# A change to a kernel

A Trainium2 kernel in Tile for eight cores. Each change is traced through the code before it is run; then its result is given, and at the end why.

## The inputs

From the reference program:

~~~python
kernel_name = 'mk_adj_preln_d2_adj_r2_505a44'
~~~

The reference program's inputs, by name, type and shape, before any split over the cores:

~~~text
x: bfloat16 [4096, 256]
adj: bfloat16 [4096, 4096]
L0_gnn_weight: bfloat16 [256, 256]
L0_gnn_bias: bfloat16 [256]
L0_gnn_node_w: bfloat16 [256, 1]
L0_gnn_edge_w: bfloat16 [256, 256]
L1_gnn_W: bfloat16 [256, 256]
~~~

## The kernel

This version passes the check below.

~~~python
import concourse.bass as bass
from concourse import mybir
BF = mybir.dt.bfloat16
F = mybir.dt.float32
ACT = mybir.ActivationFunctionType
OP = mybir.AluOpType
AX = mybir.AxisListType
NEG_BIG = -9000000000000000.0
EPS = 1e-10
CLIP = 1.0 - 1e-07
G8 = [list(range(8))]
def input_shard_spec():
    c = ("core_a", "core_b", "hbm")
    return {"x": (c, None), "adj": (c, None)}
class Order:
    def __init__(self, t0, engines):
        self.free = {e: t0 for e in engines}
        self.ev = {}
        self.ch = []
        self.n = 0
        self.now = t0
        self.log = []
    def add(self, gen, prio=0, at=0.0):
        self.ch.append([gen, prio, at, None, self.n])
        self.n += 1
    def done(self, key, extra=0.0):
        self.ev[key] = self.now + extra
    def run(self):
        live = list(self.ch)
        self.ch = []
        while live:
            best = None
            for c in list(live):
                while c[3] is None or (len(c[3]) == 2 and c[3][1] in self.ev):
                    if c[3] is not None:
                        c[2] = max(c[2], self.ev[c[3][1]])
                    try:
                        self.now = c[2]
                        c[3] = next(c[0])
                    except StopIteration:
                        live.remove(c)
                        break
                else:
                    if len(c[3]) == 2:
                        continue
                    st = max(c[2], self.free[c[3][0]])
                    k = (max(st, c[2]), c[1], c[4])
                    if best is None or k[0] < best[0][0] - 0.25 or (k[0] < best[0][0] + 0.25 and (k[1], k[0], k[2]) < (best[0][1], best[0][0], best[0][2])):
                        best = (k, c)
                    continue
            if not live:
                break
            assert best is not None, [c[3] for c in live]
            c = best[1]
            e, cost, lat = c[3]
            end = best[0][0] + cost
            self.free[e] = end
            self.log.append((best[0][0], cost, e, c[0].__name__))
            c[2] = end + lat
            self.now = end + lat
            try:
                c[3] = next(c[0])
            except StopIteration:
                live.remove(c)
            live += self.ch
            self.ch = []
def kernel(tc, ins, outs):
    nc = tc.nc
    v, s, g, pe = nc.vector, nc.scalar, nc.gpsimd, nc.tensor
    x, adj = ins["x"], ins["adj"]
    out = outs[0]
    s.preload_act_table_set("natural_log_exp_and_others")
    with tc.sbuf_pool(name="sb", bufs=1) as sb, tc.sbuf_pool(name="ov", bufs=1) as ov, tc.sbuf_pool(name="wk", bufs=2) as wk, \
            tc.psum_pool(name="pse", bufs=2) as pse, tc.psum_pool(name="pst", bufs=2) as pst, \
            tc.psum_pool(name="pso", bufs=1) as pso, tc.psum_pool(name="psm", bufs=1) as psm, \
            tc.manual_schedule(engines={mybir.EngineType.Pool, mybir.EngineType.SP, mybir.EngineType.PE, mybir.EngineType.DVE, mybir.EngineType.Activation}):
        xs = sb.tile([128, 4, 256], BF, name="xs")
        xv = x[:, :].rearrange("(t p) d -> p t d", p=128)
        nc.sync.dma_start(out=xs[:, 0:1, :], in_=xv[:, 0:1, :])
        nc.sync.dma_start(out=xs[:, 1:4, :], in_=xv[:, 1:4, :])
        ew = sb.tile([128, 2, 256], BF, name="ew")
        s.dma_start(out=ew[:], in_=ins["L0_gnn_edge_w"][:, :].rearrange("(k p) d -> p k d", p=128))
        adjn = [ov.tile([128, 8, 4, 128], BF, name=f"adjn{t}", offset=8192 * t) for t in range(4)]
        adjT = sb.tile([128, 32, 512], BF, name="adjT")
        def load_adj(t, lo, hi):
            nc.sync.dma_start(out=adjn[t][:, :, lo:hi, :], in_=adj[t * 128:(t + 1) * 128, :].rearrange("p (r t q) -> p r t q", r=8, t=4)[:, :, lo:hi, :])
        load_adj(0, 0, 2)
        wn = sb.tile([128, 2, 257], BF, name="wn")
        s.dma_start(out=wn[:, :, 0:256], in_=ins["L0_gnn_weight"][:, :].rearrange("(k p) d -> p k d", p=128))
        with nc.allow_non_contiguous_dma(reason="one column"):
            s.dma_start(out=wn[:, :, 256:257], in_=ins["L0_gnn_node_w"][:, :].rearrange("(k p) d -> p k d", p=128))
        load_adj(0, 2, 4)
        w1 = sb.tile([128, 2, 256], BF, name="w1")
        bias_b = sb.tile([128, 256], BF, name="bias_b")
        ident = sb.tile([128, 128], BF, name="ident")
        v.memset(ident[:], 0.0)
        g.affine_select(out=ident[:], in_=ident[:], pattern=[[-1, 128]], compare_op=OP.not_equal, fill=1.0, base=0, channel_multiplier=1)
        identf = sb.tile([128, 128], F, name="identf")
        onesf = sb.tile([128, 128], F, name="onesf")
        v.memset(onesf[:], 1.0)
        epsl = sb.tile([128, 1], F, name="epsl")
        v.memset(epsl[:], 1e-5)
        nln2 = sb.tile([128, 1], F, name="nln2")
        v.memset(nln2[:], -LN2)
        big = sb.tile([128, 1], F, name="big")
        v.memset(big[:], -NEG_BIG)
        pln2 = sb.tile([128, 1], F, name="pln2")
        v.memset(pln2[:], LN2)
        g.tensor_copy(identf[:], ident[:])
        xb = sb.tile([128, 4, 256], F, name="xb")
        x1 = xb
        h = sb.tile([128, 4, 256], BF, name="h")
        hT = sb.tile([128, 2, 4, 128], BF, name="hT")
        HT = sb.tile([128, 4, 2, 128], BF, name="HT")
        HTa = sb.tile([128, 8, 4, 2, 128], BF, name="HTa")
        S = sb.tile([128, 4, 256], BF, name="S")
        Sa = sb.tile([128, 8, 4, 256], BF, name="Sa")
        lg = sb.tile([128, 4], F, name="lg")
        lga = sb.tile([128, 8, 4], F, name="lga")
        Y = sb.tile([128, 4, 259], BF, name="Y")
        Ya = ov.tile([128, 8, 4, 260], BF, name="Ya", offset=0)
        h2T = sb.tile([128, 2, 512], BF, name="h2T")
        v.memset(Y[:, :, 258:259], 1.0)
        natt = sb.tile([128, 4], F, name="natt")
        scr = sb.tile([128, 2], BF, name="scr")
        ob = sb.tile([128, 4, 256], BF, name="ob")
        oa = HTa[:].rearrange("p r t k q -> p r t (k q)")
        od = Order(9.4, "PDAGMS")
        od.free["M"] = 14.8
        for key, at in {"x0": 10.9, "x1": 11.6, "x2": 11.6, "x3": 11.6, "adj0a": 15.3, "adj0b": 16.9, "ew": 12.3, "wn": 15.0}.items():
            od.ev[key] = at
        bias, em, mx, nm, sm, P, PT, sc, ops, mps, h2s, hps = {}, {}, {}, {}, {}, {}, {}, {}, {}, {}, {}, {}
        def W(key):
            return ("w", key)
        def start(t):
            yield W(f"x{t}")
            st = wk.tile([128, 6], F, name="st", bufs=4)
            mv = wk.tile([128, 2], F, name="mv", bufs=4)
            rl = wk.tile([128, 1], F, name="rl_a", bufs=4)
            rr = wk.tile([128, 1], F, name="rr_a", bufs=4)
            xc = wk.tile([128, 256], BF, name="xc", bufs=4)
            yield ("D", .34, .1)
            v.bn_stats(out=st[:], in_=xs[:, t, :])
            yield ("D", .07, .1)
            v.bn_aggr(out=mv[:], in_=st[:])
            yield ("A", .19, .1)
            s.activation(out=rl[:], in_=mv[:, 1:2], func=ACT.Ln, bias=epsl[:])
            yield ("D", .20, .1)
            v.tensor_scalar(out=xc[:], in0=xs[:, t, :], scalar1=mv[:, 0:1], scalar2=0.0, op0=OP.subtract, op1=OP.max)
            yield ("A", .09, .2)
            s.activation(out=rr[:], in_=rl[:], func=ACT.Exp, scale=-0.5)
            yield ("D", .20, .2)
            v.tensor_scalar(out=h[:, t, :], in0=xc[:], scalar1=rr[:], scalar2=None, op0=OP.mult)
            if t >= 2:
                yield W(f"hTe{t - 2}")
            yield ("P", .21, .2)
            tp = pst.tile([128, 8, 128], BF, name="pt")
            for k in range(2):
                pe.transpose(tp[:, k, :], h[:, t, k * 128:(k + 1) * 128], ident[:])
            yield ("D", .20, .2)
            v.tensor_copy(hT[:, :, t, :], tp[:, 0:2, :])
            od.done(f"hTe{t}")
            yield W("ew")
            if t >= 2:
                yield W(f"HT{t - 2}")
            yield ("P", .43, .2)
            hp = pse.tile([128, 2, 512], F, name="e")
            for m in range(2):
                for k in range(2):
                    pe.matmul(hp[:, m, 0:128], lhsT=ew[:, k, m * 128:(m + 1) * 128], rhs=hT[:, k, t, :], start=(k == 0), stop=(k == 1))
            yield ("A", .26, .2)
            s.copy(HT[:, t, :, :], hp[:, :, 0:128])
            od.done(f"HT{t}")
        def sup(t2):
            yield W("wn")
            yield W("HT3" if t2 else "HT2")
            yield W(f"hTe{2 * t2 + 1}")
            yield ("P", .86, .2)
            sp = pse.tile([128, 2, 512], F, name="e")
            for j in range(2):
                for k in range(2):
                    pe.matmul(sp[:, j, 0:257], lhsT=hT[:, k, 2 * t2 + j, :], rhs=wn[:, k, :], start=(k == 0), stop=(k == 1))
            yield ("A", .45, .1)
            s.copy(S[:, 2 * t2:2 * t2 + 2, :], sp[:, :, 0:256])
            yield ("D", .07, .2)
            v.tensor_copy(lg[:, 2 * t2:2 * t2 + 2], sp[:, :, 256])
            od.done(f"S{t2}")
        cc0 = tc.collective(replica_groups=G8, shared_outs=[HTa[:], Sa[:], lga[:]], sems=7)
        c0 = cc0.__enter__()
        def sends():
            for t in range(4):
                yield W(f"HT{t}")
                yield ("G", .05, .3)
                n = c0.remote_dma_broadcast_einops(HTa[:, :, t, :, :].rearrange("p r k q -> p r (k q)"), HT[:, t, :, :].rearrange("p k q -> p (k q)"),
                                                   remote_sem=c0.sems[t], repeat="R p f -> S p R f")
                c0.wait_inc(c0.sems[t], n, acquire=[HTa[:, :, t, :, :]])
                yield ("M", 1.46, 0)
                od.done(f"HTa{t}", .5)
            yield ("G", .2, 0)
            for lo in (0, 2):
                g.tensor_copy(adjn[1][:, 0, lo, 0:2], HT[:, 3, 0, 0:2])
                load_adj(1, lo, lo + 2)
                yield ("M", 1.6, 0)
                od.done("adj1b" if lo else "adj1a", 1.9)
            for lo in (0, 2):
                g.tensor_copy(adjn[2][:, 0, lo, 0:2], HT[:, 3, 0, 0:2])
                load_adj(2, lo, lo + 2)
                yield ("M", 1.6, 0)
                od.done("adj2b" if lo else "adj2a", 1.9)
            yield W("S1")
            yield ("G", .2, 0)
            g.tensor_copy(scr[:], S[:, 3, 0:2])
            for t in range(2):
                yield ("G", .05, .3)
                n = c0.remote_dma_broadcast_einops(Sa[:, :, 2 * t:2 * t + 2, :].rearrange("p r t d -> p r (t d)"), S[:, 2 * t:2 * t + 2, :].rearrange("p t d -> p (t d)"),
                                                   remote_sem=c0.sems[4 + t], repeat="R p f -> S p R f")
                c0.wait_inc(c0.sems[4 + t], n, acquire=[Sa[:, :, 2 * t:2 * t + 2, :]])
                yield ("M", 2.92, 0)
                od.done(f"Sa{t}", .5)
            yield ("G", .05, .3)
            n = c0.remote_dma_broadcast_einops(lga[:], lg[:], remote_sem=c0.sems[6], repeat="R p f -> S p R f")
            c0.wait_inc(c0.sems[6], n, acquire=[lga[:]])
            od.done("sent")
            cc0.__exit__(None, None, None)
            yield ("M", .05, 0)
            od.done("lga", .5)
        def gate(dst, src):
            g.tensor_copy(dst, src)
        def loads():
            yield W("sent")
            yield ("G", .1, 0)
            gate(bias_b[:, 0:2], S[:, 3, 0:2])
            gate(w1[:, 0, 0:2], S[:, 3, 0:2])
            yield ("M", .4, 0)
            s_ = nc.sync
            s_.dma_start(out=bias_b[:], in_=ins["L0_gnn_bias"][:].rearrange("(o d) -> o d", o=1).to_broadcast([128, 256]))
            s_.dma_start(out=w1[:], in_=ins["L1_gnn_W"][:, :].rearrange("(k p) d -> p k d", p=128))
            od.done("bias_b", 2.0)
            for n in (-3, 2, 3, 0, 1):
                if n < 0:
                    yield ("G", .1, 0)
                    gate(adjn[3][:, 0, 0, 0:2], S[:, 3, 0:2])
                    yield ("M", 3.2, 0)
                    load_adj(3, 0, 4)
                    od.done("adj3a", 2.0)
                    od.done("adj3b", 2.0)
                else:
                    yield ("M", 3.8, 0)
                    nc.sync.dma_start_transpose(out=adjT[:, :, n * 128:(n + 1) * 128], in_=adj[n * 128:(n + 1) * 128, :])
                    od.done(f"adjT{n}", 2.0)
            od.done("adjT", 2.0)
        def masks(t):
            if t == 0:
                yield W("hTe3")
            if t >= 2:
                yield W(f"ttr{t - 2}.3")
            bias[t] = wk.tile([128, 4, 8, 128], BF, name="bias")
            for c in range(4):
                yield W(f"adj{t}{'ab'[c // 2]}")
                if t == 0 or (t > 1 and c < 2):
                    yield ("D", .34, 0)
                    v.tensor_scalar(out=bias[t][:, c, :, :], in0=adjn[t][:, :, c, :], scalar1=0.0, scalar2=-NEG_BIG, op0=OP.is_le, op1=OP.mult)
                else:
                    yield ("A", 1.04, .1)
                    s.activation(out=bias[t][:, c, :, :], in_=adjn[t][:, :, c, :], func=ACT.Relu, scale=-1e30, bias=big[:])
                od.done(f"mask{t}.{c}")
        def resid():
            yield W("bias_b")
            for t in range(4):
                yield ("G", .62, 0)
                g.tensor_tensor(out=xb[:, t, :], in0=xs[:, t, :], in1=bias_b[:], op=OP.add)
                od.done(f"xb{t}")
        def nodes():
            yield W("lga")
            lm = sb.tile([128, 1], F, name="lm")
            yield ("D", .1, .2)
            v.tensor_reduce(out=lm[:], in_=lga[:].rearrange("p r t -> p (r t)"), op=OP.max, axis=AX.X)
            yield ("P", .1, .2)
            mp = psm.tile([128, 512], F, name="m")
            pe.transpose(mp[0:1, 0:128], lm[:], identf[:])
            yield ("D", .15, .2)
            lm1 = sb.tile([1, 1], F, name="lm1")
            v.tensor_reduce(out=lm1[:], in_=mp[0:1, 0:128], op=OP.max, axis=AX.X, negate=True)
            yield ("P", .1, .2)
            mp2 = psm.tile([128, 512], F, name="m")
            pe.matmul(mp2[:, 0:1], lhsT=onesf[0:1, :], rhs=lm1[:], start=True, stop=True)
            yield ("D", .07, .2)
            nlm = sb.tile([128, 1], F, name="nlm")
            v.tensor_copy(nlm[:], mp2[:, 0:1])
            le = sb.tile([128, 32], F, name="le")
            les = sb.tile([128, 1], F, name="les")
            yield ("A", .2, .1)
            s.activation(out=le[:], in_=lga[:].rearrange("p r t -> p (r t)"), func=ACT.Exp, bias=nlm[:], accum_out=les[:])
            yield ("A", .1, .2)
            s.activation(out=natt[:], in_=lg[:], func=ACT.Exp, bias=nlm[:])
            yield ("P", .1, .2)
            mp3 = psm.tile([128, 512], F, name="m")
            pe.matmul(mp3[:, 0:1], lhsT=onesf[:], rhs=les[:], start=True, stop=True)
            yield ("D", .07, .1)
            rls = sb.tile([128, 1], F, name="rls")
            v.reciprocal(rls[:], mp3[:, 0:1])
            od.done("y-1")
            yield ("D", .07, .1)
            v.tensor_scalar(out=natt[:], in0=natt[:], scalar1=rls[:], scalar2=None, op0=OP.mult)
            od.done("natt")
        def score(t, c):
            q = 4 * t + c
            yield W(f"HTa{c}")
            yield W(f"HT{t}")
            if q < 2:
                yield W(f"S{q}")
            if q > 0:
                yield W(f"sc{q - 1}!")
            if q >= 2:
                yield W(f"ttr{(q - 2) // 4}.{(q - 2) % 4}")
            if q % 2 == 0 and q >= 6:
                yield W(f"ex{(q // 2 - 3) // 2}.{(q // 2 - 3) % 2}")
            yield ("P", 1.05, .2)
            od.done(f"sc{q}!")
            if c == 0:
                mx[t] = wk.tile([128, 4], F, name="mx")
            if c % 2 == 0:
                em[t, c // 2] = wk.tile([128, 2, 1024], F, name="em", bufs=3)
            ep = pse.tile([128, 2, 512], F, name="e")
            for k in range(2):
                for hf in range(2):
                    pe.matmul(ep[:, hf, :], lhsT=HT[:, t, k, :], rhs=HTa[:, hf * 4:(hf + 1) * 4, c, k, :], start=(k == 0), stop=(k == 1))
            yield W(f"mask{t}.{c}")
            yield ("D", 1.14, .1)
            v.tensor_tensor_reduce(out=em[t, c // 2][:, c % 2, :], in0=ep[:].rearrange("p a b -> p (a b)"), in1=bias[t][:, c, :, :].rearrange("p a b -> p (a b)"),
                                   scale=1.0, scalar=-3e38, op0=OP.subtract, op1=OP.max, accum_out=mx[t][:, c:c + 1])
            od.done(f"ttr{t}.{c}")
            if c == 3:
                nm[t] = wk.tile([128, 1], F, name="nm")
                yield ("D", .07, .2)
                v.tensor_reduce(out=nm[t][:], in_=mx[t][:], op=OP.max, axis=AX.X, negate=True)
                od.done(f"nm{t}")
        def expo(t):
            yield W(f"nm{t}")
            sm[t] = wk.tile([128, 2], F, name="sm")
            for hf in range(2):
                n = 2 * t + hf - 3
                if n >= 0:
                    yield W(f"fl{n // 2}.{(n % 2) * 2 + 1}")
                yield ("A", 1.85, .2)
                P[t, hf] = wk.tile([128, 2, 1024], BF, name="P", bufs=3)
                s.activation(out=P[t, hf][:], in_=em[t, hf][:], func=ACT.Exp, bias=nm[t][:], accum_out=sm[t][:, hf:hf + 1])
                od.done(f"ex{t}.{hf}")
            yield W("natt")
            yield ("D", .07, .1)
            sc[t] = wk.tile([128, 1], F, name="sc")
            v.tensor_tensor(out=sc[t][:], in0=sm[t][:, 0:1], in1=sm[t][:, 1:2], op=OP.add)
            yield ("D", .07, .1)
            v.reciprocal(sc[t][:], sc[t][:])
            yield ("D", .07, .1)
            v.tensor_tensor(out=sc[t][:], in0=sc[t][:], in1=natt[:, t:t + 1], op=OP.mult)
            od.done(f"sc{t}")
        def turn(t, c):
            q = 4 * t + c
            yield W(f"ex{t}.{c // 2}")
            p = P[t, c // 2][:, c % 2, :].rearrange("p (r q) -> p r q", q=128)
            if t <= 1:
                yield ("D", .6, .2)
                v.tensor_tensor(out=p, in0=p, in1=adjn[t][:, :, c, :], op=OP.mult)
            if q >= 2:
                yield W(f"pt{(q - 2) // 4}.{(q - 2) % 4}")
            if q % 2 == 0 and q >= 6:
                n = q // 2 - 3
                yield W(f"pv{n // 2}.{(n % 2) * 2 + 1}")
            yield ("P", .55, .2)
            if c % 2 == 0:
                PT[t, c // 2] = wk.tile([128, 16, 128], BF, name="PT", bufs=3)
            tp = pst.tile([128, 8, 128], BF, name="pt")
            for r in range(8):
                pe.transpose(tp[:, r, :], P[t, c // 2][:, c % 2, r * 128:(r + 1) * 128], ident[:])
            od.done(f"fl{t}.{c}")
            dst = PT[t, c // 2][:, (c % 2) * 8:(c % 2 + 1) * 8, :]
            if t <= 1:
                yield ("A", .95, .2)
                s.copy(dst, tp[:])
            else:
                yield W(f"adjT{t}")
                yield ("D", .6, .2)
                v.tensor_tensor(out=dst, in0=tp[:], in1=adjT[:].rearrange("p (r t) i -> p t r i", t=4)[:, c, :, t * 128:(t + 1) * 128], op=OP.mult)
            od.done(f"pt{t}.{c}")
        def attend(t):
            if t > 0:
                yield W(f"o{t - 1}")
            for c in range(4):
                yield W(f"pt{t}.{c}")
                yield W(f"Sa{c // 2}")
                yield ("P", 1.06, .2)
                if c == 0:
                    ops[t] = pso.tile([128, 512], F, name="o")
                for r in range(8):
                    pe.matmul(ops[t][:, 0:256], lhsT=PT[t, c // 2][:, (c % 2) * 8 + r, :], rhs=Sa[:, r, c, :], start=(c == 0 and r == 0), stop=(c == 3 and r == 7))
                od.done(f"pv{t}.{c}")
        def chain(t):
            yield W(f"pv{t}.3")
            yield W(f"sc{t}")
            yield W(f"xb{t}")
            yield ("D", .35, .1)
            v.scalar_tensor_tensor(out=x1[:, t, :], in0=ops[t][:, 0:256], scalar=sc[t][:], in1=xb[:, t, :], op0=OP.mult, op1=OP.add)
            od.done(f"o{t}")
            st = wk.tile([128, 6], F, name="st", bufs=4)
            mv2 = wk.tile([128, 2], F, name="mv", bufs=4)
            yield ("D", .34, .1)
            v.bn_stats(out=st[:], in_=x1[:, t, :])
            yield ("D", .07, .2)
            v.bn_aggr(out=mv2[:], in_=st[:])
            rl = wk.tile([128, 1], F, name="rl_b")
            rr = wk.tile([128, 1], F, name="rr_b")
            yield ("A", .2, .1)
            s.activation(out=rl[:], in_=mv2[:, 1:2], func=ACT.Ln, bias=epsl[:])
            xc = wk.tile([128, 256], F, name="xc2")
            yield ("D", .2, .1)
            v.tensor_scalar(out=xc[:], in0=x1[:, t, :], scalar1=mv2[:, 0:1], scalar2=0.0, op0=OP.subtract, op1=OP.max)
            yield ("A", .1, .2)
            s.activation(out=rr[:], in_=rl[:], func=ACT.Exp, scale=-0.5)
            h2 = h2s[t] = wk.tile([128, 256], BF, name="h2")
            yield ("D", .2, .2)
            v.tensor_scalar(out=h2[:], in0=xc[:], scalar1=rr[:], scalar2=None, op0=OP.mult)
            od.done(f"h2.{t}")
            junk = wk.tile([128, 256], F, name="junk")
            n2 = wk.tile([128, 1], F, name="n2")
            yield W(f"y{t - 1}")
            yield ("P", .2, .2)
            mp = mps[t] = psm.tile([128, 512], F, name="m")
            tp = mp[:, 256:512].bitcast(BF).rearrange("p (k q) -> p k q", q=128)
            for k in range(2):
                pe.transpose(tp[:, k, :], h2[:, k * 128:(k + 1) * 128], ident[:])
            yield ("A", .4, .1)
            s.activation(out=junk[:], in_=h2[:], func=ACT.Square, accum_out=n2[:])
            yield ("D", .2, .2)
            v.tensor_copy(h2T[:, :, t * 128:(t + 1) * 128], tp[:, 0:2, :])
            yield ("P", .3, .2)
            for k in range(2):
                pe.matmul(mp[:, 0:256], lhsT=h2T[:, k, t * 128:(t + 1) * 128], rhs=w1[:, k, :], start=(k == 0), stop=(k == 1))
            yield ("D", .07, .2)
            v.tensor_scalar(out=n2[:], in0=n2[:], scalar1=EPS * EPS, scalar2=None, op0=OP.max)
            m2 = wk.tile([128, 1], F, name="m2")
            junk2 = wk.tile([128, 256], F, name="junk2")
            yield ("A", .45, .1)
            s.activation(out=junk2[:], in_=mp[:, 0:256], func=ACT.Square, accum_out=m2[:])
            l2 = wk.tile([128, 1], F, name="l2")
            yield ("A", .19, .1)
            s.activation(out=l2[:], in_=n2[:], func=ACT.Ln, scale=4.0)
            nn = wk.tile([128, 2], F, name="nn")
            yield ("D", .07, .1)
            v.tensor_scalar(out=m2[:], in0=m2[:], scalar1=EPS * EPS, scalar2=None, op0=OP.max)
            yield ("A", .1, .05)
            s.activation(out=nn[:, 0:1], in_=l2[:], func=ACT.Exp, scale=0.5, bias=nln2[:])
            l3 = wk.tile([128, 1], F, name="l3")
            yield ("A", .19, .0)
            s.activation(out=l3[:], in_=m2[:], func=ACT.Ln, scale=4.0)
            pm = wk.tile([128, 2], F, name="pm")
            yield ("D", .07, .1)
            v.tensor_scalar(out=pm[:, 1:2], in0=nn[:, 0:1], scalar1=CLIP, scalar2=1.0, op0=OP.min, op1=OP.add)
            yield ("A", .1, .05)
            s.activation(out=nn[:, 1:2], in_=l2[:], func=ACT.Exp, scale=-0.5, bias=pln2[:])
            yield ("D", .07, .1)
            v.tensor_scalar(out=pm[:, 0:1], in0=pm[:, 1:2], scalar1=-1.0, scalar2=2.0, op0=OP.mult, op1=OP.add)
            mn = wk.tile([128, 1], F, name="mn")
            yield ("A", .1, .05)
            s.activation(out=mn[:], in_=l3[:], func=ACT.Exp, scale=0.5, bias=nln2[:])
            rm = wk.tile([128, 1], F, name="rm")
            yield ("A", .1, .05)
            s.activation(out=rm[:], in_=l3[:], func=ACT.Exp, scale=-0.5, bias=pln2[:])
            lpm = wk.tile([128, 2], F, name="lpm")
            yield ("A", .1, .2)
            s.activation(out=lpm[:], in_=pm[:], func=ACT.Ln)
            nz = wk.tile([128, 1], F, name="nz")
            yield ("D", .07, .0)
            v.tensor_scalar(out=nz[:], in0=mn[:], scalar1=EPS, scalar2=0.5, op0=OP.is_gt, op1=OP.mult)
            ga = wk.tile([128, 1], F, name="ga")
            yield ("D", .07, .2)
            v.tensor_scalar(out=ga[:], in0=lpm[:, 1:2], scalar1=lpm[:, 0:1], scalar2=nn[:, 1:2], op0=OP.subtract, op1=OP.mult)
            E = wk.tile([128, 2], F, name="E")
            yield ("A", .1, .2)
            s.activation(out=E[:, 0:1], in_=mn[:], func=ACT.Exp, scale=ga[:])
            rz = wk.tile([128, 1], F, name="rz")
            yield ("D", .07, .0)
            v.tensor_tensor(out=rz[:], in0=rm[:], in1=nz[:], op=OP.mult)
            yield ("D", .07, .1)
            v.reciprocal(E[:, 1:2], E[:, 0:1])
            cf = wk.tile([128, 1], F, name="cf")
            yield ("D", .07, .0)
            v.tensor_scalar(out=cf[:], in0=E[:, 0:1], scalar1=E[:, 1:2], scalar2=rz[:], op0=OP.subtract, op1=OP.mult)
            ch = wk.tile([128, 1], F, name="ch")
            yield ("D", .07, .1)
            v.tensor_scalar(out=ch[:], in0=E[:, 0:1], scalar1=E[:, 1:2], scalar2=-2.0, op0=OP.add, op1=OP.add)
            yield ("D", .35, .0)
            v.tensor_scalar(out=Y[:, t, 0:256], in0=mp[:, 0:256], scalar1=cf[:], scalar2=None, op0=OP.mult)
            od.done(f"y{t}")
            gm = wk.tile([128, 1], F, name="gm")
            yield ("D", .07, .1)
            v.tensor_scalar(out=gm[:], in0=ch[:], scalar1=nz[:], scalar2=1.0, op0=OP.mult, op1=OP.add)
            yield ("D", .07, .1)
            v.tensor_scalar(out=Y[:, t, 256:257], in0=gm[:], scalar1=1e-15 - 1.0, scalar2=None, op0=OP.max)
            yield ("D", .07, .2)
            v.tensor_tensor(out=Y[:, t, 257:258], in0=gm[:], in1=Y[:, t, 256:257], op=OP.subtract)
            od.done(f"Y{t}")
        acc = []
        def share():
            yield W("adjT")
            yield W("mask2.3")
            yield W("pt0.3")
            yield W("Y0")
            ycc = tc.collective(replica_groups=G8, shared_outs=[Ya[:]], sems=4)
            cc = ycc.__enter__()
            for t in range(4):
                yield W(f"Y{t}")
                yield ("G", .05, .5)
                n = cc.remote_dma_broadcast_einops(Ya[:, :, t, 0:259], Y[:, t, :], remote_sem=cc.sems[t], repeat="R p f -> S p R f")
                cc.wait_inc(cc.sems[t], n, acquire=[Ya[:, :, t, :]])
                if t == 3:
                    ycc.__exit__(None, None, None)
                    od.done("shared")
                yield ("M", 1.5, 0)
                od.done(f"Ya{t}", .5)
        def agg():
            yield W("ttr3.3")
            yield W("pv3.3")
            for i in range(2):
                a2 = pse.tile([128, 2, 512], F, name="e")
                acc.extend([a2[:, 0, :], a2[:, 1, :]])
            seq = [(i, t) for t in range(3) for i in range(3)] + [(0, 3), (1, 3), (2, 3)] + [(3, t) for t in range(4)]
            for i, t in seq:
                yield W(f"Ya{t}")
                yield ("P", 1.07, .2)
                for r in range(8):
                    pe.matmul(acc[i][:, 0:259], lhsT=adjT[:, r * 4 + t, i * 128:(i + 1) * 128], rhs=Ya[:, r, t, 0:259], start=(t == 0 and r == 0), stop=(t == 3 and r == 7))
                if t == 3:
                    od.done(f"acc{i}")
        def epilogue(lo, n):
            def sm(tag, w=1):
                return wk.tile([128, w, n], F, name=f"{tag}_{lo}", bufs=1)
            def mul(o, a, b):
                v.tensor_tensor(out=o, in0=a, in1=b, op=OP.mult)
            D, A = ("D", .07, .1), ("A", .19, .1)
            d3 = wk.tile([128, n, 3], F, name=f"d3_{lo}", bufs=1)
            q = sm("q", 2)
            R = wk.tile([128, n, 256], F, name=f"R_{lo}", bufs=1)
            junk = wk.tile([128, 256], F, name="junk")
            for i in range(n):
                yield W(f"acc{lo + i}")
                yield ("D", .07, .1)
                v.tensor_copy(d3[:, i, :], acc[lo + i][:, 256:259])
                yield ("A", .45, .1)
                s.activation(out=junk[:], in_=acc[lo + i][:, 0:256], func=ACT.Square, accum_out=q[:, 0, i:i + 1])
            d, m, rd, sq, lq, r2 = sm("d"), sm("m"), sm("rd"), sm("sq", 2), sm("lq", 2), sm("r2", 2)
            sg, ab, g1 = sm("sg"), sm("ab"), sm("g1")
            yield D
            v.tensor_tensor(out=d[:, 0, :], in0=d3[:, :, 0], in1=d3[:, :, 1], op=OP.add)
            yield D
            v.scalar_tensor_tensor(out=m[:], in0=d[:], scalar=-1.0, in1=d[:], op0=OP.mult, op1=OP.max)
            yield D
            v.tensor_scalar(out=m[:], in0=m[:], scalar1=EPS, scalar2=None, op0=OP.max)
            yield D
            v.reciprocal(rd[:], m[:])
            yield D
            mul(sq[:, 0:1, :], q[:, 0:1, :], rd[:])
            yield D
            mul(sq[:, 0:1, :], sq[:, 0:1, :], rd[:])
            yield D
            v.tensor_scalar(out=sq[:, 1:2, :], in0=sq[:, 0:1, :], scalar1=-1.0, scalar2=-EPS, op0=OP.add, op1=OP.min)
            yield D
            v.tensor_scalar(out=sq[:, 1:2, :], in0=sq[:, 1:2, :], scalar1=-1.0, scalar2=None, op0=OP.mult)
            yield D
            v.tensor_scalar(out=sq[:, 0:1, :], in0=sq[:, 0:1, :], scalar1=4 * EPS * EPS, scalar2=None, op0=OP.max)
            yield A
            s.activation(out=lq[:], in_=sq[:], func=ACT.Ln, scale=4.0)
            yield D
            mul(sg[:, 0, :], d3[:, :, 2], d[:, 0, :])
            yield D
            v.tensor_scalar(out=sg[:], in0=sg[:], scalar1=0.0, scalar2=2.0, op0=OP.is_ge, op1=OP.mult)
            yield D
            v.tensor_scalar(out=sg[:], in0=sg[:], scalar1=-1.0, scalar2=None, op0=OP.add)
            yield A
            s.activation(out=r2[:], in_=lq[:], func=ACT.Exp, scale=0.5, bias=nln2[:])
            den, xn, pm, lpm = sm("den"), sm("xn"), sm("pm", 2), sm("lpm", 2)
            yield D
            v.tensor_scalar(out=den[:], in0=r2[:, 1:2, :], scalar1=1.0, scalar2=None, op0=OP.add)
            yield D
            v.reciprocal(den[:], den[:])
            yield D
            mul(xn[:], r2[:, 0:1, :], den[:])
            for i in range(n):
                yield ("A", .45, 0)
                s.activation(out=R[:, i, :], in_=acc[lo + i][:, 0:256], func=ACT.Relu, scale=sg[:, 0, i:i + 1])
            yield D
            v.tensor_scalar(out=pm[:, 1:2, :], in0=xn[:], scalar1=CLIP, scalar2=1.0, op0=OP.min, op1=OP.add)
            yield D
            v.tensor_scalar(out=pm[:, 0:1, :], in0=pm[:, 1:2, :], scalar1=-1.0, scalar2=2.0, op0=OP.mult, op1=OP.add)
            yield A
            s.activation(out=lpm[:], in_=pm[:], func=ACT.Ln)
            for i in range(n):
                yield ("A", .45, 0)
                s.activation(out=junk[:], in_=R[:, i, :], func=ACT.Square, accum_out=q[:, 1, i:i + 1])
            yield D
            v.scalar_tensor_tensor(out=ab[:, 0, :], in0=d3[:, :, 2], scalar=-1.0, in1=d3[:, :, 2], op0=OP.mult, op1=OP.max)
            yield D
            mul(g1[:], m[:], r2[:, 0:1, :])
            yield D
            v.reciprocal(g1[:], g1[:])
            z, c, un, e2, ru = sm("z"), sm("c"), sm("un"), sm("e2"), sm("ru")
            yield D
            v.tensor_tensor(out=z[:], in0=lpm[:, 1:2, :], in1=lpm[:, 0:1, :], op=OP.subtract)
            yield D
            mul(z[:], z[:], ab[:])
            yield D
            v.tensor_scalar(out=z[:], in0=z[:], scalar1=2 * ATCLIP, scalar2=0.5, op0=OP.min, op1=OP.mult)
            yield D
            mul(c[:], z[:], g1[:])
            qr, sr = sm("qr"), sm("sr")
            yield D
            v.tensor_scalar(out=qr[:], in0=q[:, 1:2, :], scalar1=EPS * EPS, scalar2=None, op0=OP.max)
            yield A
            s.activation(out=qr[:], in_=qr[:], func=ACT.Ln, scale=4.0)
            yield A
            s.activation(out=sr[:], in_=qr[:], func=ACT.Exp, scale=0.5, bias=nln2[:])
            yield D
            mul(un[:], c[:], sr[:])
            yield D
            v.tensor_scalar(out=un[:], in0=un[:], scalar1=EPS, scalar2=None, op0=OP.max)
            yield A
            s.activation(out=e2[:], in_=un[:], func=ACT.Exp, scale=2.0)
            yield D
            v.reciprocal(ru[:], un[:])
            yield D
            mul(c[:], c[:], ru[:])
            yield D
            v.tensor_scalar(out=e2[:], in0=e2[:], scalar1=1.0, scalar2=None, op0=OP.add)
            yield D
            v.reciprocal(e2[:], e2[:])
            yield D
            v.tensor_scalar(out=e2[:], in0=e2[:], scalar1=-2.0, scalar2=1.0, op0=OP.mult, op1=OP.add)
            yield D
            mul(c[:], c[:], e2[:])
            for i in range(n):
                yield ("D", .35, .1)
                v.scalar_tensor_tensor(out=ob[:, lo + i, :], in0=R[:, i, :], scalar=c[:, 0, i:i + 1], in1=x1[:, lo + i, :], op0=OP.mult, op1=OP.add)
                od.done(f"ob{lo + i}")
        def finish():
            yield W("shared")
            yield W("ob0")
            with tc.collective(replica_groups=G8, shared_outs=[HTa[:]], sems=4) as cc:
                for i in range(4):
                    yield W(f"ob{i}")
                    yield ("G", .05, .5)
                    n = cc.remote_dma_broadcast_einops(oa[:, :, i, :], ob[:, i, :], remote_sem=cc.sems[i], repeat="R p f -> S p R f")
                    cc.wait_inc(cc.sems[i], n, acquire=[HTa[:, :, i, :, :]])
                    yield ("M", 1.5, .4)
                    yield ("M", 1.6, 0)
                    nc.sync.dma_start(out=out[:, :].rearrange("(r t p) d -> t p r d", r=8, t=4)[i], in_=oa[:, :, i, :])
        def warm(n, key):
            if key:
                yield W(key)
            mp = psm.tile([128, 512], F, name="m")
            for _ in range(n):
                yield ("P", .11, 0)
                pe.matmul(mp[:, 0:128], lhsT=ident[:], rhs=ident[:], start=True, stop=True)
        od.add(warm(30, None), -1)
        od.add(warm(16, "S0"), -1)
        for t in range(4):
            od.add(start(t), t)
        for t in range(2):
            od.add(sup(t), 4)
        od.add(sends(), 0)
        od.add(loads(), 5)
        od.add(resid(), 6)
        od.add(nodes(), 7)
        for t in range(4):
            od.add(masks(t), 10 + 10 * t if t else 4.5)
            for c in range(4):
                od.add(score(t, c), 10 + 10 * t + c)
                od.add(turn(t, c), 24 + 10 * t + c)
            od.add(expo(t), 15 + 10 * t)
            od.add(attend(t), 28 + 10 * t)
            od.add(chain(t), 5)
        od.add(share(), 0)
        od.add(agg(), 90)
        od.add(epilogue(0, 3), 91)
        od.add(epilogue(3, 1), 92)
        od.add(finish(), 93)
        od.run()
ATCLIP = 8.317766166719343
LN2 = 0.6931471805599453
~~~

## The check

Each version is built for the chip and then run in the instruction-level simulator with its race detector on. The run must end, and the outputs must be finite and agree with the reference within bounds. A version can fail by a data race, a semaphore race, a deadlock, NaN or inf, wrong values, a read of memory that it has not written, or a refusal by the build. The simulator fills memory that was never written with NaN and refuses most reads of bytes that still belong to an earlier tile. Tile gives a tile its slot at its first write; tiles of one tag take their slots in the order in which the code first writes them, while other ready work may be reordered; a deadlock over slots is found when the kernel is built.

## Change 1, to the kernel above

~~~diff
--- before.py
+++ after.py
@@ -25,45 +25,61 @@
         self.n += 1
     def done(self, key, extra=0.0):
         self.ev[key] = self.now + extra
+    def dma(self, cost, key=None, extra=0.0, lag=0.0):
+        self.free["M"] = max(self.free["M"], self.now + lag) + cost
+        if key:
+            self.ev[key] = self.free["M"] + extra
+    def step(self, c, arg=None):
+        try:
+            c[3] = c[0].send(arg)
+            if c[3][0] != "w" and isinstance(c[3][0], str):
+                c[3] = (c[3],)
+        except StopIteration:
+            c[3] = None
+            return False
+        return True
     def run(self):
-        live = list(self.ch)
-        self.ch = []
-        while live:
+        live = []
+        while live or self.ch:
+            for c in self.ch:
+                self.now = c[2]
+                if self.step(c):
+                    live.append(c)
+            self.ch = []
             best = None
-            for c in list(live):
-                while c[3] is None or (len(c[3]) == 2 and c[3][1] in self.ev):
-                    if c[3] is not None:
-                        c[2] = max(c[2], self.ev[c[3][1]])
-                    try:
-                        self.now = c[2]
-                        c[3] = next(c[0])
-                    except StopIteration:
-                        live.remove(c)
-                        break
-                else:
-                    if len(c[3]) == 2:
+            for c in live:
+                ok = True
+                while ok and c[3][0] == "w" and c[3][1] in self.ev:
+                    self.now = c[2] = max(c[2], self.ev[c[3][1]])
+                    ok = self.step(c)
+                if not ok or c[3][0] == "w":
+                    continue
+                for o in c[3]:
+                    st = max(c[2], self.free[o[0]])
+                    q = (st, c[1], st + o[1], c[4], c, o)
+                    if len(c[3]) > 1 and o is not c[3][0] and st + o[1] >= first:
                         continue
-                    st = max(c[2], self.free[c[3][0]])
-                    k = (max(st, c[2]), c[1], c[4])
-                    if best is None or k[0] < best[0][0] - 0.25 or (k[0] < best[0][0] + 0.25 and (k[1], k[0], k[2]) < (best[0][1], best[0][0], best[0][2])):
-                        best = (k, c)
-                    continue
-            if not live:
+                    if o is c[3][0]:
+                        first = st + o[1]
+                        mine = q
+                    else:
+                        mine = q
+                st = mine[0]
+                if best is None or st < best[0] - SLACK or (st < best[0] + SLACK and (c[1], st, c[4]) < (best[1], best[0], best[3])):
+                    best = mine
+            live = [c for c in live if c[3] is not None]
+            if not live and not self.ch:
                 break
-            assert best is not None, [c[3] for c in live]
-            c = best[1]
-            e, cost, lat = c[3]
-            end = best[0][0] + cost
-            self.free[e] = end
-            self.log.append((best[0][0], cost, e, c[0].__name__))
-            c[2] = end + lat
-            self.now = end + lat
-            try:
-                c[3] = next(c[0])
-            except StopIteration:
+            if best is None:
+                assert self.ch, [c[3] for c in live]
+                continue
+            st, _, end, _, c, o = best
+            self.free[o[0]] = end
+            self.log.append((st, o[1], o[0], c[0].__name__))
+            self.now = c[2] = end + o[2]
+            if not self.step(c, o[0]):
                 live.remove(c)
-            live += self.ch
-            self.ch = []
+SLACK = 0.25
 def kernel(tc, ins, outs):
     nc = tc.nc
     v, s, g, pe = nc.vector, nc.scalar, nc.gpsimd, nc.tensor
@@ -173,82 +189,75 @@
             od.done(f"HT{t}")
         def sup(t2):
             yield W("wn")
-            yield W("HT3" if t2 else "HT2")
             yield W(f"hTe{2 * t2 + 1}")
-            yield ("P", .86, .2)
-            sp = pse.tile([128, 2, 512], F, name="e")
+            if t2:
+                yield W("S0")
+            sp = pso.tile([128, 512], F, name="o")
+            lp = psm.tile([128, 512], F, name="m")
             for j in range(2):
+                yield ("P", .22, .2)
                 for k in range(2):
-                    pe.matmul(sp[:, j, 0:257], lhsT=hT[:, k, 2 * t2 + j, :], rhs=wn[:, k, :], start=(k == 0), stop=(k == 1))
-            yield ("A", .45, .1)
-            s.copy(S[:, 2 * t2:2 * t2 + 2, :], sp[:, :, 0:256])
+                    pe.matmul(sp[:, j * 256:(j + 1) * 256], lhsT=hT[:, k, 2 * t2 + j, :], rhs=wn[:, k, 0:256], start=(k == 0), stop=(k == 1))
+                yield ("P", .1, .2)
+                for k in range(2):
+                    pe.matmul(lp[:, j:j + 1], lhsT=hT[:, k, 2 * t2 + j, :], rhs=wn[:, k, 256:257], start=(k == 0), stop=(k == 1))
+            yield ("A", .48, .2)
+            s.copy(S[:, 2 * t2:2 * t2 + 2, :], sp[:].rearrange("p (j d) -> p j d", j=2))
             yield ("D", .07, .2)
-            v.tensor_copy(lg[:, 2 * t2:2 * t2 + 2], sp[:, :, 256])
+            v.tensor_copy(lg[:, 2 * t2:2 * t2 + 2], lp[:, 0:2])
             od.done(f"S{t2}")
         cc0 = tc.collective(replica_groups=G8, shared_outs=[HTa[:], Sa[:], lga[:]], sems=7)
         c0 = cc0.__enter__()
+        def gate(dst, src):
+            g.tensor_copy(dst, src)
         def sends():
             for t in range(4):
                 yield W(f"HT{t}")
-                yield ("G", .05, .3)
+                yield ("G", .05, .2)
                 n = c0.remote_dma_broadcast_einops(HTa[:, :, t, :, :].rearrange("p r k q -> p r (k q)"), HT[:, t, :, :].rearrange("p k q -> p (k q)"),
                                                    remote_sem=c0.sems[t], repeat="R p f -> S p R f")
                 c0.wait_inc(c0.sems[t], n, acquire=[HTa[:, :, t, :, :]])
-                yield ("M", 1.46, 0)
-                od.done(f"HTa{t}", .5)
-            yield ("G", .2, 0)
-            for lo in (0, 2):
-                g.tensor_copy(adjn[1][:, 0, lo, 0:2], HT[:, 3, 0, 0:2])
-                load_adj(1, lo, lo + 2)
-                yield ("M", 1.6, 0)
-                od.done("adj1b" if lo else "adj1a", 1.9)
-            for lo in (0, 2):
-                g.tensor_copy(adjn[2][:, 0, lo, 0:2], HT[:, 3, 0, 0:2])
-                load_adj(2, lo, lo + 2)
-                yield ("M", 1.6, 0)
-                od.done("adj2b" if lo else "adj2a", 1.9)
+                od.dma(1.46, f"HTa{t}", .6, .2)
+            for t, lo in ((1, 0), (1, 2), (2, 0), (2, 2)):
+                yield ("G", .1, 0)
+                gate(adjn[t][:, 0, lo, 0:2], HT[:, 3, 0, 0:2])
+                load_adj(t, lo, lo + 2)
+                od.dma(1.6, f"adj{t}{'ab'[lo // 2]}", 1.2, 1.0)
             yield W("S1")
-            yield ("G", .2, 0)
-            g.tensor_copy(scr[:], S[:, 3, 0:2])
+            yield ("G", 1.2, 0)
+            gate(scr[:], S[:, 3, 0:2])
+            for _ in range(8):
+                gate(scr[:], scr[:])
             for t in range(2):
-                yield ("G", .05, .3)
+                yield ("G", .05, .2)
                 n = c0.remote_dma_broadcast_einops(Sa[:, :, 2 * t:2 * t + 2, :].rearrange("p r t d -> p r (t d)"), S[:, 2 * t:2 * t + 2, :].rearrange("p t d -> p (t d)"),
                                                    remote_sem=c0.sems[4 + t], repeat="R p f -> S p R f")
                 c0.wait_inc(c0.sems[4 + t], n, acquire=[Sa[:, :, 2 * t:2 * t + 2, :]])
-                yield ("M", 2.92, 0)
-                od.done(f"Sa{t}", .5)
-            yield ("G", .05, .3)
+                od.dma(2.92, f"Sa{t}", .6, .2)
+            yield ("G", .05, .2)
             n = c0.remote_dma_broadcast_einops(lga[:], lg[:], remote_sem=c0.sems[6], repeat="R p f -> S p R f")
             c0.wait_inc(c0.sems[6], n, acquire=[lga[:]])
+            od.dma(.05, "lga", .6, .2)
             od.done("sent")
             cc0.__exit__(None, None, None)
-            yield ("M", .05, 0)
-            od.done("lga", .5)
-        def gate(dst, src):
-            g.tensor_copy(dst, src)
         def loads():
             yield W("sent")
-            yield ("G", .1, 0)
+            yield ("G", .2, 0)
             gate(bias_b[:, 0:2], S[:, 3, 0:2])
             gate(w1[:, 0, 0:2], S[:, 3, 0:2])
-            yield ("M", .4, 0)
-            s_ = nc.sync
-            s_.dma_start(out=bias_b[:], in_=ins["L0_gnn_bias"][:].rearrange("(o d) -> o d", o=1).to_broadcast([128, 256]))
-            s_.dma_start(out=w1[:], in_=ins["L1_gnn_W"][:, :].rearrange("(k p) d -> p k d", p=128))
-            od.done("bias_b", 2.0)
-            for n in (-3, 2, 3, 0, 1):
-                if n < 0:
-                    yield ("G", .1, 0)
-                    gate(adjn[3][:, 0, 0, 0:2], S[:, 3, 0:2])
-                    yield ("M", 3.2, 0)
-                    load_adj(3, 0, 4)
-                    od.done("adj3a", 2.0)
-                    od.done("adj3b", 2.0)
-                else:
-                    yield ("M", 3.8, 0)
-                    nc.sync.dma_start_transpose(out=adjT[:, :, n * 128:(n + 1) * 128], in_=adj[n * 128:(n + 1) * 128, :])
-                    od.done(f"adjT{n}", 2.0)
-            od.done("adjT", 2.0)
+            nc.sync.dma_start(out=bias_b[:], in_=ins["L0_gnn_bias"][:].rearrange("(o d) -> o d", o=1).to_broadcast([128, 256]))
+            nc.sync.dma_start(out=w1[:], in_=ins["L1_gnn_W"][:, :].rearrange("(k p) d -> p k d", p=128))
+            od.dma(.6, "bias_b", 1.2, 1.0)
+            yield ("G", .1, 0)
+            gate(adjn[3][:, 0, 0, 0:2], S[:, 3, 0:2])
+            load_adj(3, 0, 4)
+            od.dma(3.2, "adj3a", 1.2)
+            od.done("adj3b", od.free["M"] + 1.2 - od.now)
+            for n in (2, 3, 0, 1):
+                od.dma(3.85, f"adjT{n}", 1.2)
+                nc.sync.dma_start_transpose(out=adjT[:, :, n * 128:(n + 1) * 128], in_=adj[n * 128:(n + 1) * 128, :])
+            od.done("adjT", od.free["M"] + 1.2 - od.now)
+        MASK = (("D", .34, .1), ("A", 1.04, .2))
         def masks(t):
             if t == 0:
                 yield W("hTe3")
@@ -257,11 +266,10 @@
             bias[t] = wk.tile([128, 4, 8, 128], BF, name="bias")
             for c in range(4):
                 yield W(f"adj{t}{'ab'[c // 2]}")
-                if t == 0 or (t > 1 and c < 2):
-                    yield ("D", .34, 0)
+                e = yield MASK
+                if e == "D":
                     v.tensor_scalar(out=bias[t][:, c, :, :], in0=adjn[t][:, :, c, :], scalar1=0.0, scalar2=-NEG_BIG, op0=OP.is_le, op1=OP.mult)
                 else:
-                    yield ("A", 1.04, .1)
                     s.activation(out=bias[t][:, c, :, :], in_=adjn[t][:, :, c, :], func=ACT.Relu, scale=-1e30, bias=big[:])
                 od.done(f"mask{t}.{c}")
         def resid():
@@ -271,6 +279,7 @@
                 g.tensor_tensor(out=xb[:, t, :], in0=xs[:, t, :], in1=bias_b[:], op=OP.add)
                 od.done(f"xb{t}")
         def nodes():
+            yield W("S1")
             yield W("lga")
             lm = sb.tile([128, 1], F, name="lm")
             yield ("D", .1, .2)
@@ -308,7 +317,7 @@
             yield W(f"HTa{c}")
             yield W(f"HT{t}")
             if q < 2:
-                yield W(f"S{q}")
+                yield W(f"HT{q + 2}")
             if q > 0:
                 yield W(f"sc{q - 1}!")
             if q >= 2:
@@ -516,8 +525,7 @@
                 if t == 3:
                     ycc.__exit__(None, None, None)
                     od.done("shared")
-                yield ("M", 1.5, 0)
-                od.done(f"Ya{t}", .5)
+                od.dma(1.5, f"Ya{t}", .5, .2)
         def agg():
             yield W("ttr3.3")
             yield W("pv3.3")
@@ -650,8 +658,8 @@
                     yield ("G", .05, .5)
                     n = cc.remote_dma_broadcast_einops(oa[:, :, i, :], ob[:, i, :], remote_sem=cc.sems[i], repeat="R p f -> S p R f")
                     cc.wait_inc(cc.sems[i], n, acquire=[HTa[:, :, i, :, :]])
-                    yield ("M", 1.5, .4)
-                    yield ("M", 1.6, 0)
+                    od.dma(1.5)
+                    od.dma(1.6)
                     nc.sync.dma_start(out=out[:, :].rearrange("(r t p) d -> t p r d", r=8, t=4)[i], in_=oa[:, :, i, :])
         def warm(n, key):
             if key:
@@ -661,7 +669,7 @@
                 yield ("P", .11, 0)
                 pe.matmul(mp[:, 0:128], lhsT=ident[:], rhs=ident[:], start=True, stop=True)
         od.add(warm(30, None), -1)
-        od.add(warm(16, "S0"), -1)
+        od.add(warm(12, "hTe3"), 3.5)
         for t in range(4):
             od.add(start(t), t)
         for t in range(2):
~~~

### Trace

1. The diff in order.
- `Order`: new `dma`, `step` and `run`. Each yield becomes a tuple of options, and `dma` advances `free["M"]` without a yield.
- `sup`: loses `W("HT3" if t2 else "HT2")` and gains `W("S0")` for t2=1. Its PSUM moves from tag "e" (pse, bufs=2) to `sp` of tag "o" (pso, bufs=1) and `lp` of tag "m" (psm, bufs=1). Its PE work becomes four yields.
- `sends`, `loads`, `share`, `finish`: modelled DMA times; `gate` repeated on `scr`.
- `masks`: picks D or A from `MASK`.
- `nodes`: gains `W("S1")`.
- `score`: q<2 waits `HT{q + 2}` instead of `S{q}`.
- `warm`: second call becomes 12 matmuls after "hTe3" at priority 3.5; it was 16 after "S0" at -1.

2. `step` and `run`. `c[0].send(None)` starts a generator. `("D",.34,.1)` has a str other than "w" first, so it is wrapped. `("w", key)` stays, and `MASK` stays a tuple of tuples. `first` is set on the first option before the second is tested. `step` sends the engine to the generator, so `e = yield MASK` receives "D" or "A". No Python failure shows.

3. `sup` operands. `sp[:, j*256:(j+1)*256]` fills 512 fp32, one 2 KiB bank. `lp[:, j:j+1]` is two columns of another bank. Groups j=0 and j=1 run one after another in each bank, so the second `start` clears only bits of a finished group, which the Trainium skill says leaves data alone. `s.copy` reads PSUM [128,2,256] into `S` of equal shape. These are legal.

4. `masks`: both branches write the whole `bias[t][:, c]` from `adjn`. Score still waits `mask{t}.{c}`. Closed by `yield W(f"mask{t}.{c}")`.

5. Eight extra `gate(scr[:], scr[:])` follow a gate that writes both columns of `scr`, so nothing unwritten is read. `lga` sends come after `W("S1")`, so `lg` is written.

6. Question: can the three users of tag "m" (one slot) interleave in PE program order? Users early on are `warm(30)`, `lp` of `sup(0)` and `sup(1)`, and `warm(12)`. The first warm runs 30 × .11 from 9.4 to 12.7, before any `lp`, since `sup(0)` waits wn=15.0. That pair closes. The second warm waits only hTe3, and nothing ties it to S0 any longer. The order has to be simulated.

7. Early trips of the order (start times, lower priority number preferred within .25).
- start0: bn_stats D 10.90, aggr 11.34, Ln 11.51, sub 11.80, Exp 12.10, mult 12.39, transposes P 12.79, copy D 13.20, hTe0=13.60, P 13.60–14.03, HT0 copy A 14.23, HT0=14.69.
- start1: bn_stats 12.00, aggr 12.59, Ln 12.76, sub 13.40, Exp 13.70, mult 14.01, P 14.41, copy 14.82–15.02, hTe1=15.22, P 15.22–15.65, HT1=16.31.
- start2: bn_stats 12.66, sub 14.21, mult 15.02, P 15.65–15.86, copy 16.06, hTe2=16.46.
- start3: bn_stats 13.67, aggr 14.41, Ln 14.60, sub 15.22, Exp 15.52, mult 15.81 or 16.26 (a tie at the slack).

8. `sup(0)` is ready at 15.22 (wn 15.0, hTe1 15.22). Its first P step, `sp` j=0, gets 15.86–16.08, ready 16.28. Start2's P .43 is at 16.46 with priority 2, inside .25, so it goes first: 16.46–16.89. Start3's transposes, priority 3, follow at 16.89–17.10 under either tie result of step 7. Its copy is at 17.30 and hTe3=17.70.

9. `sup(0)` step 2, `pe.matmul(lp[:, j:j+1], ...)` with j=0, is at 17.10, which is .60 before start3 and warm2 at 17.70, so it is picked: 17.10–17.20. This is the first write of `lp`, which takes the only "m" slot. Step 3, `sp` j=1, starts 17.40, .30 before 17.70, so it goes: 17.40–17.62, ready 17.82.

10. At that point start3's P .43 stands at 17.70 with priority 3, and goes 17.70–18.13. Both warm2 (ready 17.70, priority 3.5) and `sup(0)` step 4 (ready 17.82, priority 4) then have st 18.13. The test `(c[1], st, c[4]) < ...` chooses 3.5. So warm2's first `pe.matmul(mp[:, 0:128], ...)` is written before `lp` j=1. The mask and HT3 steps use D and A and cannot change the PE order; score has priority 10.

11. Does the choice hang on a thin margin? The .30 lead in step 9 is .05 over the slack. If it were lost, start3 and then warm2 would still precede `sup(0)`, with `lp` j=0 already written at 17.10. Warm2 has the lower number wherever starts tie, and `sup(0)` still has two P steps to go after 17.20. The interleaving holds in both cases.

12. Resulting PE order: `lp` j=0; `sp` j=1; start3's matmuls; warm2's first matmul into a new "m" tile; later `lp` j=1. The new tile can take its slot only when `lp` is released. `lp`'s last access is `v.tensor_copy(lg[:, 2 * t2:2 * t2 + 2], lp[:, 0:2])`, which needs `lp` j=1. That matmul stands behind warm2's on PE, and `tc.manual_schedule(engines={... PE ...})` names PE. Each waits for the other.

13. Could free reordering pull `lp` j=1 forward? The printed lines place PE under the manual schedule, and the code spends waits such as `W(f"y{t - 1}")` before each `psm.tile` to keep that order safe. The new warm has no such wait. Some doubt remains only about that reordering.

14. Other places, briefly. `sp` tag "o": `sup(1)` waits S0, and `attend` waits Sa, after S1, so that slot closes. `nodes` waits S1, so its "m" tiles follow both `lp`. The pse tag loses two users, and score's `HT{q + 2}` keeps both tiles evacuated first.

15. Weighing: no race or wrong operand was found. The one fault is the cycle over the single psm slot between `lp` of `sup(0)` and warm2. It is fixed by the computed order, not by run timing, and would be met when the kernel is built. The forecast is a deadlock.

Verdict before the run: it deadlocks (chance of passing: 10 in 100).

### Result

The version deadlocked.

~~~text
concourse.bass_interp.DeadlockException: Deadlock detected!
Tile m_299 (needed by I-312, InstMatmult from kernel.py::670) is waiting for a slot of tag 'm' (without tag= or offset=, a tile's tag is its name) of pool 'psm' (bufs=1); all of that tag's slots are held by m_268.
If the tiles on a line above must be live at the same time, raise bufs= for their tag or give some of them another tag.
Core 0, ins I-313, InstMatmult from kernel.py::670 deadlocked waiting for instruction I-312, InstMatmult from kernel.py::670 to start in instruction I-313
Core 0, ins I-314, InstMatmult from kernel.py::670 deadlocked waiting for instruction I-313, InstMatmult from kernel.py::670 to start in instruction I-314
Core 0, ins I-335, InstMatmult from kernel.py::670 deadlocked waiting for instruction I-334, InstMatmult from kernels/tile_own_a
~~~

## Trying a fix

Steps 10 to 12 found this: m_299, needed by I-312 at line 670, is the second warm tile; m_268 is likely `lp` of `sup(0)`. The key "hTe3" set it off. Waiting for "S0" places the `lg` copy first; psm has one slot.

~~~diff
--- before.py
+++ after.py
@@ -670,5 +670,5 @@
                 pe.matmul(mp[:, 0:128], lhsT=ident[:], rhs=ident[:], start=True, stop=True)
         od.add(warm(30, None), -1)
-        od.add(warm(12, "hTe3"), 3.5)
+        od.add(warm(12, "S0"), 3.5)
         for t in range(4):
             od.add(start(t), t)
~~~

"S0" is set after both `lp` groups and the `lg` copy are written, so the slot's release depends only on earlier instructions. `sup(1)` becomes ready at the same moment with priority 4, so the twelve matmuls at 3.5 stay together ahead of its `lp`. `nodes` waits for "S1". The remaining risk is a later order that the first deadlock hid, such as `Ya` written over `adjn[1]` too early; its waits make that unlikely. Chance of passing: 86 in 100.

The patched version passed the check.

The run confirms that the "S0" key ends the slot deadlock. Only the warm's key differs, and the first warm's 30 matmuls are all queued earlier, so m_268 was the `lp` of `sup(0)`. The patched version was not run on a chip. The patch cures the fault for the check by putting both `lp` groups and their copy before the second warm tile. It gives up the change's "hTe3" start and the overlap with the rest of `sup(0)`, but keeps 12 matmuls at priority 3.5. The pass does not prove the forecast's order against `sup(1)`.

## Why change 1 failed

By the check's description, a tile takes its slot at its first write, and tiles of one tag are first written in code order. With one slot, a tile's last read must therefore not depend on work queued behind the next tile's first write. Before the change, `warm(16, "S0")` waited until `sup(0)` had finished, and `sup` used tag "e" of `pse`, so nothing could split an "m" tile there.

On a chip. The build stops while the instructions are being ordered, so no program exists and nothing reaches a chip.

The trace in hindsight. Step 6, which saw that nothing ties the second warm to "S0" any longer, and the cycle of step 12 decided it.

Step 7 is false from start1's bn_stats on, because it leaves the first warm, at priority -1 and first in the list until 12.7, out of the choices. When that warm stands at 11.93, start0's subtract at 11.80 is not .25 earlier but start1's bn_stats at 11.60 is, so start1 goes at 11.60 and not 12.00, and start0's subtract waits until 11.94. The clock times that steps 7 to 10 build on this are therefore not the model's, though the slot cycle they lead to is the one reported. The messages do not print the rest of the PE order.

Step 8 is also false on its own numbers in "under either tie result of step 7". If start3's multiply went first at 15.81, its transposes were ready at 16.21 and tied again with start2's 16.46. Winning that tie gives hTe3=17.02, with warm2 ahead of both `lp` matmuls and no cycle through `lp`. Only the other outcomes give 16.89.

The failing result does not settle that tie, which rests on step 7's wrong times; it shows that the slot was already held when the warm tile asked for it. It also settles step 13's doubt: `lp` j=1 was not pulled forward. Step 13 is false where it puts a wait before each `psm.tile`: `warm(30, None)` has none, and in `nodes` no `W` wait stands directly before `mp2` or `mp3`. The patched version does not depend on these near-ties, since "S0" is set only after `sup(0)` has made its last read of `lp`.

To carry over. When a hand-ordered Tile kernel moves a tile to a one-slot tag and splits its writes over several yields, check that no other tile of that tag can have its first write queued ahead of work that the held tile's last read still needs, and follow near-ties in the order model to the end.
